# A change to a kernel

A Trainium2 kernel in raw Bass. Each change is traced through the code before it is run; then its result is given, and at the end why.

## The inputs

From the reference program:

~~~python
kernel_name = 'mk_xattn_ffn_d2_seqx_r4_d37f6e'
~~~

The reference program's inputs, by name, type and shape:

~~~text
x: float32 [8, 512, 256]
ctx_1024: float32 [8, 512, 256]
L0_xattn_ig_kernel: float32 [768, 4]
L0_xattn_ig_bias: float32 [4]
L0_xattn_fg_kernel: float32 [768, 4]
L0_xattn_fg_bias: float32 [4]
L0_xattn_outnorm_weight: float32 [4, 64]
L0_ffn_w1: float32 [256, 1024]
L0_ffn_b1: float32 [1024]
L0_ffn_w2: float32 [1024, 256]
L0_ffn_b2: float32 [256]
L1_xattn_W_Query: float32 [256, 1024]
L1_xattn_W_Key: float32 [256, 1024]
L1_xattn_W_Value: float32 [256, 1024]
L1_xattn_W_Output: float32 [1024, 256]
L1_xattn_B_Query: float32 [1024]
L1_xattn_B_Key: float32 [1024]
L1_xattn_B_Value: float32 [1024]
L1_xattn_B_Output: float32 [256]
L1_ffn_gate_w: float32 [8, 256]
L1_ffn_w1: float32 [8, 256, 256]
L1_ffn_w2: float32 [8, 256, 256]
~~~

## The kernel

This version passes the check below. Parts that the changes do not touch are left out, as marked.

~~~python
from contextlib import ExitStack
import concourse.bass as bass
from concourse import mybir
F32 = mybir.dt.float32
BF16 = mybir.dt.bfloat16
I32 = mybir.dt.int32
U32 = mybir.dt.uint32
ALU = mybir.AluOpType
ACT = mybir.ActivationFunctionType
AX = mybir.AxisListType
ds = bass.ds
P = 128
B, S, D = 8, 512, 256
N = B * S
TPB = S // P
NT = N // P
DC = D // P
MH, MD = 4, 64
F = 1024
FC = F // P
# ... lines 21 to 23 left out
CAP = N // E
# ... lines 25 to 30 left out
def sems(ctx, nc, phase, names):
    return {n: ctx.enter_context(nc.semaphore(f"{phase}_{n}")) for n in names.split()}
def wait_apart(eng, sem, value):
    eng.wait_ge(sem, value)
    eng.nop(nofuse=True)
def norm_batch_dve(dve, s, i, x_all, tmp, wait_free):
    for t in range(TPB):
        ins = dve.bn_stats(tmp["stats"][:, t, :], x_all[:, ds(i * TPB + t, 1), :].rearrange("p a d -> p (a d)"))
    ins.then_inc(s["stats"], 1)
    wait_apart(dve, s["stats"], i + 1)
    for t in range(TPB):
        ins = dve.bn_aggr(tmp["mv"][:, t, :], tmp["stats"][:, t, :])
    ins.then_inc(s["mv"], 1)
    dve.wait_ge(s["mv"], i + 1)
    dve.tensor_scalar(tmp["ve"][:, :], tmp["mv"][:, :, 1], LN_EPS, None, ALU.add).then_inc(s["ve"], 1)
    wait_free()
    dve.wait_ge(s["rstd"], i + 1)
    for t in range(TPB):
        ins = dve.tensor_scalar(tmp["xn"][:, t, :], x_all[:, ds(i * TPB + t, 1), :].rearrange("p a d -> p (a d)"),
                                tmp["mv"][:, t, 0:1], tmp["rstd"][:, t:t + 1], ALU.subtract, ALU.mult)
    ins.then_inc(s["xn"], 1)
def norm_batch_pool(pool, s, i, tmp, minus_half):
    wait_apart(pool, s["ve"], i + 1)
    pool.tensor_tensor(tmp["rstd"][:, :], tmp["ve"][:, :], minus_half[:, 0:TPB], ALU.pow).then_inc(s["rstd"], 1)
def norm_tmp(sb, count):
    return [{"stats": sb(f"stats{n}", [P, TPB, 6], F32), "mv": sb(f"mv{n}", [P, TPB, 2], F32),
             "ve": sb(f"ve{n}", [P, TPB], F32), "rstd": sb(f"rstd{n}", [P, TPB], F32),
             "xn": sb(f"xn{n}", [P, TPB, D], F32)} for n in range(count)]
def allocator(ctx, nc, phase):
    def sb(name, shape, dt):
        return ctx.enter_context(nc.sbuf_tensor(f"{phase}_{name}", shape, dt))
    return sb
def setup(nc, c, x, x_all):
    with ExitStack() as ctx:
        s = sems(ctx, nc, "st", "x zero fill")
        with nc.Block() as block:
            @block.sync
            def _(sp):
                xv = x.rearrange("b (t p) d -> p (b t) d", p=P)
                for i in range(B):
                    sp.dma_start(x_all[:, i * TPB:(i + 1) * TPB, :], xv[:, i * TPB:(i + 1) * TPB, :]).then_inc(s["x"], 16)
                sp.wait_ge(s["x"], 16 * B)
# ... lines 73 to 97 left out
def mlstm_gates(nc, c, x_all, xnT_all, ctxT_all, cols, gate_rows, max_rows, ctx_in, ig_kernel, ig_bias, fg_kernel,
# ... lines 99 to 101 left out
    with ExitStack() as ctx:
        sb = allocator(ctx, nc, "mg")
        tmp = norm_tmp(sb, 2)
        ctx_s = sb("ctx", [P, 2, TPB, D], F32)
# ... lines 106 to 111 left out
        ps = ctx.enter_context(nc.psum_tensor("mg_ps", [P, 8, 512], F32))
        XN_BANK, CTX_BANK, GATE_BANK, COL_BANK = 0, 2, 4, 6
        s = sems(ctx, nc, "mg", "w bias wset gw ctx0 ctx1 stats mv ve rstd xn xn_turned ctx_turned xnT ctxT gates own own_stored "
                 "ig_in fg_in rows act_rows cols_ps cols max_stored")
        cv = ctx_in.rearrange("b (t p) d -> b p t d", p=P)
        ident = c["ident"]
        BANKS_FREE = 2
        with nc.Block() as block:
            @block.sync
            def _(sp):
# ... lines 122 to 135 left out
                sp.dma_start(gbias[0:MH, :], ig_bias.rearrange("(h a) -> h a", a=1)).then_inc(s["bias"], 16)
                sp.dma_start(gbias[32:32 + MH, :], fg_bias.rearrange("(h a) -> h a", a=1)).then_inc(s["bias"], 16)
# ... lines 138 to 152 left out
            def _(pool):
                pool.memset(gbias[:, :], 0.0).then_inc(s["wset"], 1)
                with pool.Fori(0, B // 2) as pair:
                    for par in range(2):
                        norm_batch_pool(pool, s, pair * 2 + par, tmp[par], c["minus_half"])
            @block.tensor
            def _(pe):
                def turn(i, par):
                    pe.wait_ge(s["xn"], i + 1)
                    pe.wait_ge(s["xnT"], i)
                    for k in range(DC):
                        for t in range(TPB):
                            ins = pe.transpose(ps[:, XN_BANK + k, P * t:P * t + P],
                                               tmp[par]["xn"][:, t, P * k:P * k + P], ident[:, :])
                    ins.then_inc(s["xn_turned"], 1)
                    pe.wait_ge(s[f"ctx{par}"], 16 * (i // 2 + 1))
                    pe.wait_ge(s["ctxT"], i)
                    for k in range(DC):
                        for t in range(TPB):
                            ins = pe.transpose(ps[:, CTX_BANK + k, P * t:P * t + P], ctx_s[:, par, t, P * k:P * k + P],
                                               ident[:, :])
                    ins.then_inc(s["ctx_turned"], 1)
# ... lines 175 to 201 left out
            def _(act):
                def keep_turned(i):
                    act.wait_ge(s["xn_turned"], i + 1)
                    for k in range(DC):
                        ins = act.copy(xnT_all[:, k, ds(i * S, S)], ps[:, XN_BANK + k, :])
                    ins.then_inc(s["xnT"], 1)
                    act.wait_ge(s["ctx_turned"], i + 1)
                    for k in range(DC):
                        ins = act.copy(ctxT_all[:, k, ds(i * S, S)], ps[:, CTX_BANK + k, :])
                    ins.then_inc(s["ctxT"], 1)
                def keep_gates(i, par):
                    act.wait_ge(s["gates"], i + 1)
                    act.activation(own[:, ds(i, 1), :].rearrange("h a n -> h (a n)"), ps[0:GW, GATE_BANK + par, :],
                                   ACT.Identity, bias=gbias[:, :]).then_inc(s["own"], 1)
                act.wait_ge(s["bias"], 32)
# ... lines 217 to 227 left out
                act.activation(lfg[:, :], efg[:, :], ACT.Ln, bias=1.0).then_inc(s["act_rows"], 1)
# ... lines 229 to 231 left out
            def _(dve):
                dve.sem_inc(s["own"], BANKS_FREE)
# ... lines 234 to 236 left out
                for half in range(2):
# ... lines 238 to 240 left out
                    dve.tensor_tensor(dst[:, DC:2 * DC, :], src[:, DC:2 * DC, :], src[:, 2 * DC:3 * DC, :],
                                      ALU.add).then_inc(s["gw"], 1)
                norm_batch_dve(dve, s, 0, x_all, tmp[0], lambda: None)
                norm_batch_dve(dve, s, 1, x_all, tmp[1], lambda: None)
                with dve.Fori(1, B // 2) as pair:
                    for par in range(2):
                        i = pair * 2 + par
                        norm_batch_dve(dve, s, i, x_all, tmp[par], lambda: dve.wait_ge(s["xn_turned"], i - 1))
# ... lines 249 to 265 left out
def mlstm_mix(nc, c, x_all, xnT_all, ctxT_all, cols, max_rows, ctx_in, outnorm):
    OFF = [0, 512, 896, 1152]
    LEN = [S - P * t for t in range(TPB)]
    PACK = sum(LEN)
    U = MH * B
    with ExitStack() as ctx:
        sb = allocator(ctx, nc, "mm")
# ... lines 273 to 279 left out
        hT = sb("hT", [MD + 1, 2, S], F32)
# ... lines 281 to 284 left out
        ps = ctx.enter_context(nc.psum_tensor("mm_ps", [P, 8, 512], F32))
        M_BANK, C_BANK, H_BANK, TURN_BANK = 0, 2, 5, 7
        s = sems(ctx, nc, "mm", "w ones qkT mrow vaug m_ps d_exp d_masked c_ps c pv hT h_turned hs fin fin_pow out")
# ... lines 288 to 306 left out
        def wait_count(eng, sem, value):
            if not isinstance(value, int) or value > 0:
                eng.wait_ge(sem, value)
        with nc.Block() as block:
            @block.sync
            def _(sp):
                def load(i, par):
                    sp.dma_start(mrow[:, par, :], max_rows[ds(i, 1), :, :].rearrange("a h n -> (a h) n")
                                 ).then_inc(s["mrow"], 16)
                    sp.dma_start(qT[:, par, :, :], xnT_all[:, :, ds(i * S, S)]).then_inc(s["qkT"], 16)
                    sp.dma_start(kT[:, par, :, :], ctxT_all[:, :, ds(i * S, S)]).then_inc(s["qkT"], 16)
                    for t in range(TPB):
                        sp.dma_start(vaug[:, par, t, :, 0:MD], cv[ds(i, 1), :, t, :].rearrange(
                            "a p (h d) -> p (a h) d", h=MH)).then_inc(s["vaug"], 16)
                load(0, 0)
                row = outnorm.rearrange("h d -> (h d)").rearrange("(a n) -> a n", a=1)
                sp.dma_start(w_row[:, :], row.broadcast_to([P, D])).then_inc(s["w"], 16)
                sp.wait_ge(s["pv"], 1)
                load(1, 1)
                with sp.Fori(0, B // 2 - 1) as pair:
                    for par in range(2):
                        i = pair * 2 + par + 2
                        sp.wait_ge(s["pv"], MH * (i - 1) + 1)
                        load(i, par)
            @block.tensor
            def _(pe):
# ... lines 333 to 337 left out
                def turn_head(u, i, par, h):
                    wait_count(pe, s["hs"], u)
                    wait_apart(pe, s["hT"], u + 1)
# ... lines 341 to 344 left out
                def scores(u, i, par, h):
                    pe.wait_ge(s["qkT"], 32 * (i + 1))
                    lo = MD * (h % 2)
                    for t in range(TPB):
                        bank, at = (t, 0) if t < 3 else (2, LEN[2])
# ... lines 350 to 356 left out
                def values(u, i, par, h):
                    pe.wait_ge(s["vaug"], 16 * TPB * (i + 1))
                    wait_count(pe, s["hT"], u - 1)
                    pe.wait_ge(s["c"], u * 3 + 3)
                    for t in range(TPB):
                        ins = pe.matmul(ps[0:MD + 1, H_BANK + h % 2, P * t:S], vaug[:, par, t, h, :],
# ... lines 363 to 374 left out
            def _(act):
                def decay(u, i, par, h):
                    act.wait_ge(s["m_ps"], u + 1)
                    wait_count(act, s["c"], u * 3 - 3)
                    for t in range(TPB):
                        ins = act.activation(Dm[:, h % 2, OFF[t]:OFF[t] + LEN[t]], ps[:, M_BANK + h % 2, P * t:S],
                                             ACT.Exp, scale=-1.0, bias=cols[:, 0, t, ds(u, 1)])
                    ins.then_inc(s["d_exp"], 1)
                def keep_outputs(u, i, par, h):
                    act.wait_ge(s["pv"], u + 1)
                    wait_count(act, s["h_turned"], u - 1)
                    act.copy(hT[:, h % 2, :], ps[0:MD + 1, H_BANK + h % 2, :]).then_inc(s["hT"], 1)
# ... lines 387 to 394 left out
            def _(pool):
# ... lines 396 to 401 left out
                def add_heads(i):
                    wait_apart(pool, s["fin"], 11 * i + 11)
                    pool.tensor_tensor(nrm[:, 7, :], nrm[:, 6, :], c["minus_half"][:, 0:MH * TPB],
# ... lines 405 to 412 left out
                    xv = x_all[:, ds(i * TPB, TPB), :].rearrange("p t (h d) -> p h t d", h=MH)
                    pool.tensor_tensor(xv, xv, hv, ALU.add).then_inc(s["out"], 1)
# ... lines 415 to 425 left out
            def _(dve):
                def weigh(u, i, par, h):
                    dve.wait_ge(s["d_masked"], TPB * (u + 1))
                    wait_count(dve, s["pv"], u - 1)
                    for bank in range(3):
                        dve.wait_ge(s["c_ps"], u * 3 + bank + 1)
                        lo, n = OFF[bank], (LEN[bank] if bank < 2 else LEN[2] + LEN[3])
                        dve.scalar_tensor_tensor(out=C[:, h % 2, lo:lo + n], in0=ps[:, C_BANK + bank, 0:n],
                                                 scalar=MD ** -0.5, in1=Dm[:, h % 2, lo:lo + n],
                                                 op0=ALU.mult, op1=ALU.mult).then_inc(s["c"], 1)
                def keep_head(u, i, par, h):
                    dve.wait_ge(s["h_turned"], u + 1)
                    dve.tensor_copy(hs[:, par, h, :, :], ps[:, TURN_BANK, 0:TPB * (MD + 1)].rearrange(
                        "p (t d) -> p t d", t=TPB)).then_inc(s["hs"], 1)
                def finish_heads(i, par, part):
# ... lines 441 to 443 left out
                    if part == 0:
# ... lines 445 to 450 left out
                        fin(dve.tensor_tensor(n0, n0, cols[:, 1, :, ds(i * MH, MH)].rearrange("p t h -> p h t"),
                                              ALU.max), 2)
                        fin(dve.tensor_scalar(nrm[:, 1, :], nrm[:, 0, :], MIX_EPS, None, ALU.add), 3)
# ... lines 454 to 456 left out
                    elif part == 1:
                        fin(dve.tensor_reduce(nrm[:, 3, :], hw[:, :, :], AX.X, ALU.add), 6)
                        fin(dve.tensor_scalar(nrm[:, 4, :], nrm[:, 3, :], 1.0 / MD, None, ALU.mult), 7)
                        fin(dve.tensor_tensor(hw[:, :, :], hw[:, :, :], wide(4), ALU.subtract), 8)
                    else:
                        fin(dve.tensor_tensor(sq[:, :, :], hw[:, :, :], hw[:, :, :], ALU.mult), 9)
                        fin(dve.tensor_reduce(nrm[:, 5, :], sq[:, :, :], AX.X, ALU.add), 10)
                        fin(dve.tensor_scalar(nrm[:, 6, :], nrm[:, 5, :], 1.0 / MD, MIX_EPS, ALU.mult, ALU.add), 11)
# ... lines 465 to 472 left out
def norm_and_turn(nc, c, phase, x_all, xnT_all, rows=None):
    with ExitStack() as ctx:
        sb = allocator(ctx, nc, phase)
        tmp = norm_tmp(sb, 1)[0]
        ps = ctx.enter_context(nc.psum_tensor(f"{phase}_ps", [P, DC, 512], F32))
        s = sems(ctx, nc, phase, "stats mv ve rstd xn turned out stored")
        FREE_AT_START = "turned stored out".split()
        with nc.Block() as block:
            @block.gpsimd
            def _(pool):
                with pool.Fori(0, B) as i:
                    norm_batch_pool(pool, s, i, tmp, c["minus_half"])
            @block.vector
            def _(dve):
                for name in FREE_AT_START:
                    dve.sem_inc(s[name], 1)
                with dve.Fori(0, B) as i:
                    def wait_free():
                        dve.wait_ge(s["turned"], i + 1)
                        if rows is not None:
                            dve.wait_ge(s["stored"], 16 * i + 1)
                    norm_batch_dve(dve, s, i, x_all, tmp, wait_free)
            @block.tensor
            def _(pe):
                with pe.Fori(0, B) as i:
                    pe.wait_ge(s["xn"], i + 1)
                    pe.wait_ge(s["out"], i + 1)
                    for k in range(DC):
                        for t in range(TPB):
                            ins = pe.transpose(ps[:, k, P * t:P * t + P], tmp["xn"][:, t, P * k:P * k + P],
                                               c["ident"][:, :])
                    ins.then_inc(s["turned"], 1)
            @block.scalar
            def _(act):
                with act.Fori(0, B) as i:
                    act.wait_ge(s["turned"], i + 2)
                    for k in range(DC):
                        ins = act.copy(xnT_all[:, k, ds(i * S, S)], ps[:, k, :])
                    ins.then_inc(s["out"], 1)
            if rows is not None:
                @block.sync
                def _(sp):
                    rv = rows.rearrange("(b t p) d -> b p t d", p=P, t=TPB)
                    with sp.Fori(0, B) as i:
                        sp.wait_ge(s["xn"], i + 1)
                        sp.dma_start(rv[ds(i, 1), :, :, 0:D].rearrange("a p t d -> p (a t) d"),
                                     tmp["xn"][:, :, :]).then_inc(s["stored"], 16)
                    sp.wait_ge(s["stored"], 16 * B + 1)
# ... lines 521 to 534 stand in the diff
                sp.dma_start(w1_s[:, :, :], w1.rearrange("(c p) f -> p c f", p=P)).then_inc(s["w"], 16)
# ... lines 536 to 582 stand in the diff
    F32R = mybir.dt.float32r
    with ExitStack() as ctx:
        sb = allocator(ctx, nc, "at")
        w_next = sb("w_next", [P, 3, DC, P], F32)
        b_next = sb("b_next", [P, 3], F32)
        w_s = sb("w", [P, 3, DC, P], F32)
        b_s = sb("b", [P, 3], F32)
        wo_s = sb("wo", [P, HP, D], F32)
        bo_s = sb("bo", [P, D], F32)
        q2 = sb("q2", [P, 2, 2, S], F32R)
        k_own = sb("k_own", [P, 2, S], F32R)
        k2 = sb("k2", [P, 2, 2, 2, S], F32R)
        vT = sb("vT", [P, S], F32)
        V = sb("V", [P, 2, TPB, P], F32)
        Pr = sb("Pr", [P, 4, S], F32)
        PT = sb("PT", [P, 2, 2, TPB, S], F32)
        oT = sb("oT", [P, S], F32)
        nmax = sb("nmax", [P, 4], F32)
        rsum = sb("rsum", [P, 4], F32)
        rinv = sb("rinv", [P, 4], F32)
        ps = ctx.enter_context(nc.psum_tensor("at_ps", [P, 8, 512], F32))
        S_BANK, T_BANK, A_BANK, O_BANK, Y_BANK = 0, 2, 4, 6, 7
        s = sems(ctx, nc, "at", "w wo bo scaled q_ps qh ql k_ps kh kl k2 v_ps vT vturned V s_ps nmax exp rinv pn t_ps "
                 "pt_v pt_a pv oT y_ps x bo_add")
        w_dram = [W.rearrange("(c p) n -> p c n", p=P) for W in (Wq, Wk, Wv)]
# ... lines 608 to 613 left out
        def every_unit(eng, body, begin_pair=None):
            body(0, 0, first=True)
            with eng.Fori(0, HP - 1) as hp:
                if begin_pair:
                    begin_pair(hp)
                with eng.Fori(0, B // 2 - 1) as pair:
# ... lines 620 to 623 left out
            with eng.Fori(0, B // 2 - 1) as pair:
                body(pair * 2 + (U - B + 1), 1)
                body(pair * 2 + (U - B + 2), 0)
            body(U - 1, 1, last=True)
            body(U, 0, drain=True)
        def wait_turned_copies(eng, u, n):
            eng.wait_ge(s["pt_v"], u * BY_DVE[NBL] + BY_DVE[n])
            if BY_ACT[n]:
                eng.wait_ge(s["pt_a"], u * BY_ACT[NBL] + BY_ACT[n])
        with nc.Block() as block:
            @block.sync
            def _(sp):
                def load_qkv(hp):
                    for k in range(3):
                        sp.dma_start(w_next[:, k, :, :], w_dram[k][:, :, ds(hp * P, P)]).then_inc(s["w"], 16)
                        sp.dma_start(b_next[:, k:k + 1], b_dram[k][:, ds(hp, 1)], allow_slow_non_contiguous=True
# ... lines 640 to 649 left out
                sp.dma_start(bo_s[:, :], Bo.rearrange("(a d) -> a d", a=1).broadcast_to([P, D])).then_inc(s["bo"], 16)
                double_keys(0, 0)
                def body(u, par, first=False, last=False, switch=None, drain=False):
                    if drain or last:
# ... lines 654 to 660 left out
            def _(pe):
                def project(u, k):
                    src = xnT_all if k == 0 else ctxT_all
# ... lines 664 to 671 left out
                    for d in range(DC):
                        ins = pe.matmul(ps[:, A_BANK + k % 2, :], w_s[:, k, d, :], src[:, d, ds(b * S, S)],
                                        start=d == 0, stop=d == DC - 1)
                    ins.then_inc(s[("q_ps", "k_ps", "v_ps")[k]], 1)
                def turn_values(u):
                    pe.wait_ge(s["vT"], u + 1)
                    pe.wait_ge(s["kl"], u + 1)
                    for t in range(TPB):
                        ins = pe.transpose(ps[:, A_BANK + 1, P * t:P * t + P], vT[:, P * t:P * t + P], c["ident"][:, :])
                    ins.then_inc(s["vturned"], 1)
                def score(u, par, j, first):
                    if j >= 2 or not first:
# ... lines 684 to 692 left out
                def turn(u, j, first=False):
                    pe.wait_ge(s["pn"], NBL * u + j + 1)
                    if j >= 2:
                        wait_turned_copies(pe, u, j - 1)
                    elif not first:
                        wait_turned_copies(pe, u - 1, NBL - 1 + j)
                    for t in range(TPB):
                        ins = pe.transpose(ps[:, T_BANK + j % 2, P * t:P * t + P], Pr[:, j % 4, P * t:P * t + P],
                                           c["ident"][:, :])
                    ins.then_inc(s["t_ps"], 1)
# ... lines 703 to 712 left out
                def output(u, half):
# ... lines 714 to 716 left out
                    for t in (2 * half, 2 * half + 1):
                        ins = pe.matmul(ps[:, Y_BANK - half, D * (t % 2):D * (t % 2) + D], oT[:, P * t:P * t + P],
                                        wo_s[:, ds(u // B, 1), :].rearrange("p a d -> p (a d)"), start=True, stop=True)
                    ins.then_inc(s["y_ps"], 1)
                def body(u, par, first=False, last=False, switch=None, drain=False):
                    for j in range(NBL):
                        if not drain:
                            score(u, par, j, first)
                        if j >= 2 and not drain:
                            turn(u, j - 2, first)
                        if j < 2 and not first:
                            turn(u - 1, NBL - 2 + j)
                        if j < 3 and not last and not drain:
                            project(u + 1, j)
                        if j in (3, 4) and not first:
                            weigh_values(u - 1, 1 - par, j - 3)
                        if j == 5 and not last and not drain:
                            turn_values(u + 1)
                        if j in (6, 7) and not first:
# ... lines 736 to 741 left out
            def _(act):
                def queries(u, par):
                    act.wait_ge(s["q_ps"], u + 1)
                    for h in range(2):
                        own = slice(AD * h, AD * h + AD)
                        ins = act.activation(q2[own, par, h, :], ps[own, A_BANK, :], ACT.Identity, bias=b_s[own, 0:1])
# ... lines 748 to 754 left out
                def values(u):
                    act.wait_ge(s["v_ps"], u + 1)
                    act.wait_ge(s["vturned"], u)
                    act.activation(vT[:, :], ps[:, A_BANK, :], ACT.Identity, bias=b_s[:, 2:3]).then_inc(s["vT"], 1)
                def body(u, par, first=False, last=False, switch=None, drain=False):
                    ahead = not last and not drain
                    for j in range(NBL):
                        if not drain:
# ... lines 763 to 765 left out
                            act.activation(Pr[:, j % 4, :], ps[:, S_BANK + j % 2, :], ACT.Exp,
                                           bias=nmax[:, j % 4:j % 4 + 1], accum_out=rsum[:, j % 4:j % 4 + 1]
# ... lines 768 to 774 left out
                        if j == 5 and not first:
                            act.wait_ge(s["pv"], u)
                            act.copy(oT[:, :], ps[:, O_BANK, :]).then_inc(s["oT"], 1)
# ... lines 778 to 789 left out
            def _(pool):
                def body(u, par, first=False, last=False, switch=None, drain=False):
                    if drain:
                        return
                    for j in range(NBL):
                        wait_apart(pool, s["rinv"], NBL * u + j + 1)
                        pool.tensor_scalar(Pr[:, j % 4, :], Pr[:, j % 4, :], rinv[:, j % 4:j % 4 + 1], 1.0,
                                           ALU.mult, ALU.mult).then_inc(s["pn"], 1)
                every_unit(pool, body)
            @block.vector
            def _(dve):
# ... lines 801 to 808 left out
                def keys(u):
                    dve.wait_ge(s["kh"], u + 1)
                    dve.scalar_tensor_tensor(out=k_own[:, 1, :], in0=ps[:, A_BANK + 1, :], scalar=b_s[:, 1:2],
                                             in1=k_own[:, 0, :], op0=ALU.add, op1=ALU.subtract).then_inc(s["kl"], 1)
# ... lines 813 to 830 left out
                def add_out(u, half):
                    dve.wait_ge(s["y_ps"], 2 * u + half + 1)
                    xv = x_all[:, ds((u % B) * TPB + 2 * half, 2), :].rearrange("p t d -> p (t d)")
                    dve.tensor_tensor(xv, ps[:, Y_BANK - half, :], xv, ALU.add).then_inc(s["x"], 1)
# ... lines 835 to 840 left out
                def body(u, par, first=False, last=False, switch=None, drain=False):
                    ahead = not last and not drain
# ... lines 843 to 874 left out
                with dve.Fori(0, NT) as t:
                    xv = x_all[:, ds(t, 1), :].rearrange("p a d -> p (a d)")
                    dve.tensor_tensor(xv, xv, bo_s[:, :], ALU.add).then_inc(s["bo_add"], 1)
def router(nc, c, xnT_all, gate_w, rows, prob, final, idx_get, idx_put, valid):
    with ExitStack() as ctx:
        sb = allocator(ctx, nc, "ro")
# ... lines 881 to 887 left out
        before = sb("before", [P, NT, E], F32)
# ... lines 889 to 897 left out
        step = sb("step", [P, E], F32)
# ... lines 899 to 911 left out
        ps = ctx.enter_context(nc.psum_tensor("ro_ps", [P, 4, 512], F32))
        s = sems(ctx, nc, "ro", "gw gT_ps gT l_ps lT lt_ps lg v ones_mm pre_mm prob exp slot_ps built")
# ... lines 914 to 921 left out
        FREE_AT_START = "lT lg".split()
        with nc.Block() as block:
            @block.sync
            def _(sp):
                sp.dma_start(gw[:, :], gate_w).then_inc(s["gw"], 16)
                sp.wait_ge(s["prob"], 1)
                with nc.allow_non_contiguous_dma("8 probabilities per row"):
                    sp.dma_start(rows.rearrange("(t p) d -> p t d", p=P)[:, :, D:ROW], prob[:, :, :]).then_inc(s["gw"], 16)
                sp.wait_ge(s["gw"], 32)
            @block.scalar
            def _(act):
                act.wait_ge(s["v"], 2)
                act.activation(flat(lg), flat(lg), ACT.Exp).then_inc(s["exp"], 1)
# ... lines 935 to 969 left out
            def _(dve):
                for name in FREE_AT_START:
                    dve.sem_inc(s[name], 1)
# ... lines 973 to 1079 left out
def experts(nc, c, rows, ysum, w1, w2, idx_get, idx_put, valid):
    EC = EF // P
    with ExitStack() as ctx:
        sb = allocator(ctx, nc, "ex")
# ... lines 1084 to 1091 left out
        hT = sb("hT", [P, EC, CAP], F32)
        y = sb("y", [P, 2, CT, D], F32)
        ps = ctx.enter_context(nc.psum_tensor("ex_ps", [P, 8, 512], F32))
        W_BANK, X_BANK, H_BANK, Y_BANK = 0, 2, 4, 6
        s = sems(ctx, nc, "ex", "w0 w1 ix ix_put got0 got1 w_ps wT x_ps xT sc h_ps hT y_ps y put landed")
# ... lines 1097 to 1106 left out
        with nc.Block() as block:
            @block.sync
            def _(sp):
                def load(e, par):
                    sp.dma_start(w1_in[:, par, :, :], w1[ds(e, 1)].rearrange("a (c p) d -> p (a c) d", p=P)
                                 ).then_inc(s[f"w{par}"], 16)
                    sp.dma_start(w2_in[:, par, :, :], w2[ds(e, 1)].rearrange("a (c p) f -> p (a c) f", p=P)
                                 ).then_inc(s[f"w{par}"], 16)
                load(0, 0)
                load(1, 1)
                with sp.Fori(1, E // 2) as pair:
                    for par in range(2):
                        e = pair * 2 + par
                        sp.wait_ge(s["w_ps"], 2 * (e - 1))
                        load(e, par)
            @block.gpsimd
            def _(pool):
# ... lines 1124 to 1135 left out
                def step(e, par):
                    if not is_last(e):
                        gather(e + 1, 1 - par)
                    if not is_first(e):
                        wait_apart(pool, s["put"], 16 * CT * e)
                    pool.sem_inc(s["landed"], 1)
                    pool.tensor_copy(ix[:, par, 1, :], idx_put[:, ds(e, 1), :].rearrange("p a t -> p (a t)")
                                     ).then_inc(s["ix_put"], 1)
                    wait_apart(pool, s["ix_put"], e + 1)
                    wait_apart(pool, s["y"], e + 1)
                    for t in range(CT):
                        pool.indirect_dma_start(
                            out=ysum, out_offset=bass.IndirectOffsetOnAxis(ap=ix[:, par, 1, t:t + 1], axis=0),
                            in_=y[:, par, t, :], in_offset=None, compute_op=ALU.add).then_inc(s["put"], 16)
                gather(0, 0)
                every_expert(pool, step)
                pool.wait_ge(s["put"], 16 * CT * E)
            @block.tensor
            def _(pe):
                def turn_weights(e, par):
# ... lines 1156 to 1158 left out
                    for k in range(DC):
                        for f in range(EC):
                            ins = pe.transpose(ps[:, W_BANK, (k * EC + f) * P:(k * EC + f + 1) * P],
                                               w1_in[:, par, f, P * k:P * k + P], c["ident"][:, :])
                    ins.then_inc(s["w_ps"], 1)
                    for f in range(EC):
                        for k in range(DC):
                            ins = pe.transpose(ps[:, W_BANK + 1, (f * DC + k) * P:(f * DC + k + 1) * P],
                                               w2_in[:, par, k, P * f:P * f + P], c["ident"][:, :])
                    ins.then_inc(s["w_ps"], 1)
                def turn_tokens(e, par):
# ... lines 1170 to 1172 left out
                    for k in range(DC):
                        for t in range(CT):
                            ins = pe.transpose(ps[:, X_BANK + k, P * t:P * t + P], xg[:, par, t, P * k:P * k + P],
                                               c["ident"][:, :])
                    ins.then_inc(s["x_ps"], 1)
                def step(e, par):
                    pe.wait_ge(s["wT"], 2 * e + 2)
                    pe.wait_ge(s["xT"], e + 1)
                    for f in range(EC):
                        for k in range(DC):
                            ins = pe.matmul(ps[:, H_BANK + f, :], w1T[:, par, k, P * f:P * f + P], xT[:, par, k, :],
# ... lines 1184 to 1187 left out
                    pe.wait_ge(s["hT"], EC * (e + 1))
                    if not is_first(e):
                        pe.wait_ge(s["y"], e)
                    for t in range(CT):
                        for f in range(EC):
                            ins = pe.matmul(ps[:, Y_BANK + t // 2, D * (t % 2):D * (t % 2) + D],
                                            hT[:, f, P * t:P * t + P], w2T[:, par, f, :], start=f == 0,
                                            stop=f == EC - 1)
                    ins.then_inc(s["y_ps"], 1)
# ... lines 1197 to 1200 left out
                every_expert(pe, step)
            @block.scalar
            def _(act):
                def keep_tokens(e, par):
                    act.wait_ge(s["x_ps"], e + 1)
                    for k in range(DC):
                        ins = act.copy(xT[:, par, k, :], ps[:, X_BANK + k, :])
                    ins.then_inc(s["xT"], 1)
                def step(e, par):
                    if not is_first(e):
                        act.wait_ge(s["y_ps"], e)
                    for f in range(EC):
                        act.wait_ge(s["h_ps"], EC * e + f + 1)
                        act.activation(hT[:, f, :], ps[:, H_BANK + f, :], ACT.Gelu).then_inc(s["hT"], 1)
                    if not is_last(e):
                        keep_tokens(e + 1, 1 - par)
                keep_tokens(0, 0)
                every_expert(act, step)
            @block.vector
            def _(dve):
# ... lines 1221 to 1227 left out
                def step(e, par):
                    if not is_last(e):
                        keep_weights(e + 1, 1 - par)
                    if not is_first(e):
                        dve.wait_ge(s["y"], e)
                    dve.wait_ge(s[f"got{par}"], 16 * CT * (e // 2 + 1))
                    dve.tensor_tensor(sc[:, :], xg[:, par, :, ds(e + D, 1)].rearrange("p t a -> p (t a)"),
                                      valid[:, ds(e, 1), :].rearrange("p a t -> p (a t)"), ALU.mult
                                      ).then_inc(s["sc"], 1)
                    dve.wait_ge(s["sc"], e + 1)
                    dve.wait_ge(s["y_ps"], e + 1)
                    if not is_first(e):
                        dve.wait_ge(s["landed"], e)
                    for t in range(CT):
                        ins = dve.tensor_scalar(y[:, par, t, :],
                                                ps[:, Y_BANK + t // 2, D * (t % 2):D * (t % 2) + D],
                                                sc[:, t:t + 1], None, ALU.mult)
                    ins.then_inc(s["y"], 1)
                keep_weights(0, 0)
                every_expert(dve, step)
def clear_sum(nc, ysum):
    with ExitStack() as ctx:
        z = ctx.enter_context(nc.sbuf_tensor("cl_z", [P, D], F32))
        s = sems(ctx, nc, "cl", "z out")
# ... lines 1252 to 1254 left out
            def _(dve):
                dve.memset(z[:, :], 0.0).then_inc(s["z"], 1)
            @block.sync
            def _(sp):
                sp.wait_ge(s["z"], 1)
                yv = ysum.rearrange("(t p) d -> t p d", p=P)
                for t in range(R):
                    sp.dma_start(yv[t], z[:, :]).then_inc(s["out"], 16)
                sp.wait_ge(s["out"], 16 * R)
def finish(nc, x_all, ysum, out):
    with ExitStack() as ctx:
        y = ctx.enter_context(nc.sbuf_tensor("fi_y", [P, 2, TPB, D], F32))
        s = sems(ctx, nc, "fi", "y0 y1 sum out")
        yv = ysum[0:N, :].rearrange("(t p) d -> p t d", p=P)
        ov = out.rearrange("b (t p) d -> p (b t) d", p=P)
        with nc.Block() as block:
            @block.sync
            def _(sp):
                for i in range(B):
                    if i >= 2:
                        sp.wait_ge(s["sum"], i - 1)
                    sp.dma_start(y[:, i % 2, :, :], yv[:, i * TPB:(i + 1) * TPB, :]).then_inc(s[f"y{i % 2}"], 16)
            @block.vector
            def _(dve):
                for i in range(B):
                    dve.wait_ge(s[f"y{i % 2}"], 16 * (i // 2 + 1))
                    xv = x_all[:, i * TPB:(i + 1) * TPB, :]
                    dve.tensor_tensor(xv, xv, y[:, i % 2, :, :], ALU.add).then_inc(s["sum"], 1)
            @block.scalar
            def _(act):
                for i in range(B):
                    act.wait_ge(s["sum"], i + 1)
                    act.dma_start(ov[:, i * TPB:(i + 1) * TPB, :], x_all[:, i * TPB:(i + 1) * TPB, :]).then_inc(s["out"], 16)
                act.wait_ge(s["out"], 16 * B)
def build(nc, a, rows, ysum, gate_rows, max_rows, out):
    with ExitStack() as ctx:
        sb = allocator(ctx, nc, "k")
        x_all = sb("x", [P, NT, D], F32)
        c = {"ident": sb("ident", [P, P], F32), "sel": sb("sel", [MH, MH, P], F32), "lower": sb("lower", [P, P], F32),
             "lower_bf": sb("lower_bf", [P, P], BF16), "ones_row": sb("ones_row", [P, S], F32),
             "ones_bf": sb("ones_bf", [P, P], BF16), "minus_half": sb("minus_half", [P, 16], F32),
             "earlier": sb("earlier", [P, E, E], F32), "slot": sb("slot", [P, P], F32), "part": sb("part", [P, 1], F32),
             "tile_no": sb("tile_no", [P, NT], F32), "spare": sb("spare", [P, 1], F32)}
        setup(nc, c, a["x"], x_all)
        with nc.Block() as block:
            @block.vector
            def _(dve):
                dve.tensor_copy(c["lower_bf"][:, :], c["lower"][:, :])
        with ExitStack() as mid:
            sbm = allocator(mid, nc, "m")
            ctxT_all = sbm("ctxT", [P, DC, N], F32)
            xnT_all = sbm("xnT", [P, DC, N], F32)
            with ExitStack() as mix:
                cols = allocator(mix, nc, "mx")("cols", [P, 2, TPB, MH * B], F32)
                mlstm_gates(nc, c, x_all, xnT_all, ctxT_all, cols, gate_rows, max_rows, a["ctx_1024"],
                            a["L0_xattn_ig_kernel"], a["L0_xattn_ig_bias"], a["L0_xattn_fg_kernel"],
# ... lines 1311 to 1319 stand in the diff
        clear_sum(nc, ysum)
        prob = sb("prob", [P, NT, E], F32)
        final = sb("final", [P, NT, E], F32)
        idx_get = sb("idx_get", [P, E, CT], I32)
        idx_put = sb("idx_put", [P, E, CT], I32)
        valid = sb("valid", [P, E, CT], F32)
        with ExitStack() as mid:
            xnT_all = allocator(mid, nc, "r")("xnT", [P, DC, N], F32)
            norm_and_turn(nc, c, "n3", x_all, xnT_all, rows)
            router(nc, c, xnT_all, a["L1_ffn_gate_w"], rows, prob, final, idx_get, idx_put, valid)
        experts(nc, c, rows, ysum, a["L1_ffn_w1"], a["L1_ffn_w2"], idx_get, idx_put, valid)
        finish(nc, x_all, ysum, out)
_INS = ["x", "ctx_1024", "L0_xattn_ig_kernel", "L0_xattn_ig_bias", "L0_xattn_fg_kernel", "L0_xattn_fg_bias",
        "L0_xattn_outnorm_weight", "L0_ffn_w1", "L0_ffn_b1", "L0_ffn_w2", "L0_ffn_b2", "L1_xattn_W_Query",
        "L1_xattn_W_Key", "L1_xattn_W_Value", "L1_xattn_W_Output", "L1_xattn_B_Query", "L1_xattn_B_Key",
        "L1_xattn_B_Value", "L1_xattn_B_Output", "L1_ffn_gate_w", "L1_ffn_w1", "L1_ffn_w2"]
def kernel(**inputs):
    import numpy as np
    import concourse.bacc as bacc
    from concourse.bass_utils import run_bass_kernel_spmd as run
    nc = bacc.Bacc("TRN2", target_bir_lowering=False, num_devices=1)
    arrays, aps = {}, {}
    for name in _INS:
        arr = np.ascontiguousarray(inputs[name])
        arrays[f"in_{name}"] = arr
        aps[name] = nc.dram_tensor(f"in_{name}", arr.shape, mybir.dt.from_np(arr.dtype), kind="ExternalInput").ap()
    rows = nc.dram_tensor("rows", (N, ROW), F32, kind="Internal").ap()
    ysum = nc.dram_tensor("ysum", (N + SPARE, D), F32, kind="Internal").ap()
    out = nc.dram_tensor("out_0", (B, S, D), F32, kind="ExternalOutput").ap()
    gate_rows = nc.dram_tensor("gate_rows", (2, B, MH, S), F32, kind="Internal").ap()
    max_rows = nc.dram_tensor("max_rows", (B, MH, S), F32, kind="Internal").ap()
# ... lines 1351 to 1353 left out
~~~

## The check

Each version is built for the chip and then run in the instruction-level simulator with its race detector on. The run must end, and the outputs must be finite and agree with the reference within bounds. A version can fail by a data race, a semaphore race, a deadlock, NaN or inf, wrong values, a read of memory that it has not written, or a refusal by the build. The simulator fills memory that was never written with NaN and refuses most reads of bytes that still belong to an earlier tile.

## Change 1, to the kernel above

~~~diff
--- before.py
+++ after.py
@@ -521,14 +521,24 @@
 def mlp(nc, c, x_all, xnT_all, w1, b1, w2, b2):
     with ExitStack() as ctx:
         sb = allocator(ctx, nc, "mlp")
+        tmp_in, tmp_out = norm_tmp(sb, 2)
         w1_s = sb("w1", [P, DC, F], F32)
         w2_s = sb("w2", [P, FC, D], F32)
         b1_s = sb("b1", [P, FC], F32)
         b2_s = sb("b2", [P, D], F32)
         hT = sb("hT", [P, FC, S], F32)
         ps = ctx.enter_context(nc.psum_tensor("mlp_ps", [P, 8, 512], F32))
+        H_BANK, Y_BANK, TURN_BANK = 0, 4, 6
+        YB = TPB // 2
         s = sems(ctx, nc, "mlp", "w h_ps hT y_ps y b")
-        FREE_AT_START = "y y_ps".split()
+        s_in = sems(ctx, nc, "mli", "stats mv ve rstd xn turned out")
+        s_out = sems(ctx, nc, "mlo", "stats mv ve rstd xn turned out")
+        FREE_AT_START = [s["y"], s["y_ps"], s_in["turned"], s_out["turned"], s_out["out"]]
+        def every_row(eng, step):
+            step(0, first=True)
+            with eng.Fori(1, B - 1) as i:
+                step(i)
+            step(B - 1, last=True)
         with nc.Block() as block:
             @block.sync
             def _(sp):
@@ -536,47 +546,96 @@
                 sp.dma_start(w2_s[:, :, :], w2.rearrange("(c p) d -> p c d", p=P)).then_inc(s["w"], 16)
                 sp.dma_start(b1_s[:, :], b1.rearrange("(c p) -> p c", p=P), allow_slow_non_contiguous=True).then_inc(s["w"], 16)
                 sp.dma_start(b2_s[:, :], b2.rearrange("(a d) -> a d", a=1).broadcast_to([P, D])).then_inc(s["w"], 16)
+            @block.gpsimd
+            def _(pool):
+                def step(i, first=False, last=False):
+                    if not last:
+                        norm_batch_pool(pool, s_in, i + 1, tmp_in, c["minus_half"])
+                    norm_batch_pool(pool, s_out, i, tmp_out, c["minus_half"])
+                norm_batch_pool(pool, s_in, 0, tmp_in, c["minus_half"])
+                every_row(pool, step)
             @block.tensor
             def _(pe):
-                pe.wait_ge(s["w"], 64)
-                with pe.Fori(0, B) as i:
+                def turn(sn, i, tmp):
+                    pe.wait_ge(sn["xn"], i + 1)
+                    for k in range(DC):
+                        for t in range(TPB):
+                            ins = pe.transpose(ps[:, TURN_BANK + k, P * t:P * t + P], tmp["xn"][:, t, P * k:P * k + P],
+                                               c["ident"][:, :])
+                    ins.then_inc(sn["turned"], 1)
+                def step(i, first=False, last=False):
+                    pe.wait_ge(s_in["out"], i + 1)
                     for f in range(FC):
                         if f >= 4:
                             pe.wait_ge(s["hT"], FC * i + f - 3)
                         for k in range(DC):
-                            ins = pe.matmul(ps[:, f % 4, :], w1_s[:, k, P * f:P * f + P], xnT_all[:, k, ds(i * S, S)],
-                                            start=k == 0, stop=k == DC - 1)
+                            ins = pe.matmul(ps[:, H_BANK + f % 4, :], w1_s[:, k, P * f:P * f + P],
+                                            xnT_all[:, k, ds(i * S, S)], start=k == 0, stop=k == DC - 1)
                         ins.then_inc(s["h_ps"], 1)
-                    pe.wait_ge(s["y"], TPB * i + 1)
+                    if not last:
+                        pe.wait_ge(s_out["out"], i + (1 if first else 0))
+                        turn(s_in, i + 1, tmp_in)
+                    pe.wait_ge(s["y"], YB * i + 1)
                     pe.wait_ge(s["hT"], FC * i + FC)
                     for t in range(TPB):
                         for f in range(FC):
-                            ins = pe.matmul(ps[:, 4 + t, 0:D], hT[:, f, P * t:P * t + P], w2_s[:, f, :],
-                                            start=f == 0, stop=f == FC - 1)
-                        ins.then_inc(s["y_ps"], 1)
+                            ins = pe.matmul(ps[:, Y_BANK + t // 2, D * (t % 2):D * (t % 2) + D],
+                                            hT[:, f, P * t:P * t + P], w2_s[:, f, :], start=f == 0, stop=f == FC - 1)
+                        if t % 2:
+                            ins.then_inc(s["y_ps"], 1)
+                    if not first:
+                        if not last:
+                            pe.wait_ge(s_in["out"], i + 2)
+                        turn(s_out, i - 1, tmp_out)
+                turn(s_in, 0, tmp_in)
+                pe.wait_ge(s["w"], 64)
+                every_row(pe, step)
+                pe.wait_ge(s_out["out"], B)
+                turn(s_out, B - 1, tmp_out)
             @block.scalar
             def _(act):
-                act.wait_ge(s["w"], 64)
-                with act.Fori(0, B) as i:
-                    act.wait_ge(s["y_ps"], TPB * i + 1)
+                def keep_turned(sn, i):
+                    act.wait_ge(sn["turned"], i + 2)
+                    for k in range(DC):
+                        ins = act.copy(xnT_all[:, k, ds(i * S, S)], ps[:, TURN_BANK + k, :])
+                    ins.then_inc(sn["out"], 1)
+                def step(i, first=False, last=False):
+                    act.wait_ge(s["y_ps"], YB * i + 1)
                     for f in range(FC):
                         act.wait_ge(s["h_ps"], FC * i + f + 1)
-                        act.activation(hT[:, f, :], ps[:, f % 4, :], ACT.Gelu, bias=b1_s[:, f:f + 1]).then_inc(s["hT"], 1)
+                        act.activation(hT[:, f, :], ps[:, H_BANK + f % 4, :], ACT.Gelu, bias=b1_s[:, f:f + 1]
+                                       ).then_inc(s["hT"], 1)
+                    if not last:
+                        keep_turned(s_in, i + 1)
+                    if not first:
+                        keep_turned(s_out, i - 1)
+                keep_turned(s_in, 0)
+                act.wait_ge(s["w"], 64)
+                every_row(act, step)
+                keep_turned(s_out, B - 1)
             @block.vector
             def _(dve):
-                for name in FREE_AT_START:
-                    dve.sem_inc(s[name], 1)
-                dve.wait_ge(s["w"], 64)
-                with dve.Fori(0, B) as i:
-                    for t in range(TPB):
-                        dve.wait_ge(s["y_ps"], TPB * i + t + 2)
-                        xv = x_all[:, ds(i * TPB + t, 1), :].rearrange("p a d -> p (a d)")
-                        dve.tensor_tensor(xv, ps[:, 4 + t, 0:D], xv, ALU.add).then_inc(s["y"], 1)
-                    dve.wait_ge(s["y"], TPB * i + TPB + 1)
+                for sem in FREE_AT_START:
+                    dve.sem_inc(sem, 1)
+                def norm(sn, i, tmp):
+                    norm_batch_dve(dve, sn, i, x_all, tmp, lambda: dve.wait_ge(sn["turned"], i + 1))
+                def step(i, first=False, last=False):
+                    if not last:
+                        norm(s_in, i + 1, tmp_in)
+                    for bank in range(YB):
+                        dve.wait_ge(s["y_ps"], YB * i + bank + 2)
+                        xv = x_all[:, ds(i * TPB + 2 * bank, 2), :].rearrange("p t d -> p (t d)")
+                        dve.tensor_tensor(xv, ps[:, Y_BANK + bank, :], xv, ALU.add).then_inc(s["y"], 1)
+                    dve.wait_ge(s["y"], YB * i + YB + 1)
                     for t in range(TPB):
                         xv = x_all[:, ds(i * TPB + t, 1), :].rearrange("p a d -> p (a d)")
                         ins = dve.tensor_tensor(xv, xv, b2_s[:, :], ALU.add)
                     ins.then_inc(s["b"], 1)
+                    wait_apart(dve, s["b"], i + 1)
+                    norm(s_out, i, tmp_out)
+                norm(s_in, 0, tmp_in)
+                dve.wait_ge(s["w"], 64)
+                every_row(dve, step)
 def attention(nc, c, x_all, xnT_all, ctxT_all, Wq, Wk, Wv, Wo, Bq, Bk, Bv, Bo):
     U = HP * B
     NBL = 2 * TPB
@@ -1311,9 +1370,7 @@
                             a["L0_xattn_fg_bias"])
                 mlstm_mix(nc, c, x_all, xnT_all, ctxT_all, cols, max_rows, a["ctx_1024"],
                           a["L0_xattn_outnorm_weight"])
-            norm_and_turn(nc, c, "n1", x_all, xnT_all)
             mlp(nc, c, x_all, xnT_all, a["L0_ffn_w1"], a["L0_ffn_b1"], a["L0_ffn_w2"], a["L0_ffn_b2"])
-            norm_and_turn(nc, c, "n2", x_all, xnT_all)
             attention(nc, c, x_all, xnT_all, ctxT_all, a["L1_xattn_W_Query"], a["L1_xattn_W_Key"],
                       a["L1_xattn_W_Value"], a["L1_xattn_W_Output"], a["L1_xattn_B_Query"], a["L1_xattn_B_Key"],
                       a["L1_xattn_B_Value"], a["L1_xattn_B_Output"])
~~~

### Trace

1. The diff, in order.
 - `mlp` gains `tmp_in, tmp_out = norm_tmp(sb, 2)`, under names `mlp_stats0` to `mlp_xn1`.
 - PSUM is renamed: H_BANK 0 (banks 0-3), Y_BANK 4 (now 4-5), TURN_BANK 6 (6-7). YB = 2.
 - New semaphore sets `mli` and `mlo`, seven each. `FREE_AT_START` now holds y, y_ps, in.turned, out.turned and out.out.
 - `every_row` runs step 0, a loop over 1..6, then step 7.
 - A gpsimd block computes both rstd streams.
 - PE gains `turn`. The Y matmuls pack two t per bank, with one y_ps increment per bank.
 - ACT gains `keep_turned` for both streams, into `xnT_all`.
 - DVE gains `norm`. Its residual adds are 512 wide.
 - The calls `norm_and_turn` "n1" and "n2" are removed.

2. Allocation and names. Each tmp holds 4 KiB of xn plus about 150 bytes, so the growth is some 8.3 KiB per partition. x_all, xnT_all and ctxT_all take 32 KiB each, and mlp's own weights and hT about 33 KiB, so a close sum is not needed. The PSUM tensor keeps its 8 banks, and 0-3, 4-5 and 6-7 are disjoint. `norm_tmp` returns a list of two, so the unpacking works. The phase has 20 semaphores, of the 256 on the core, of which some are reserved.

3. Start values. DVE runs `dve.sem_inc(sem, 1)` five times before `norm(s_in, 0, tmp_in)`. Can another engine's increment come first and meet a wait meant for these? PE's first increment of in.turned follows `pe.wait_ge(sn["xn"], 1)`, which DVE raises after all five. Increments of y_ps come later on PE. ACT's first out.out increment follows out.turned >= 2, which needs out.xn. All are ordered behind the sem_incs. in.out starts at 0, and its uses must match that.

4. In stream, counts. turn(s_in, j) takes turned to j+2, and `keep_turned` waits `i + 2`, the same value. keep_in(j) takes in.out to j+1. PE step i waits `s_in["out"], i + 1`, which is keep_in(i). DVE `norm(s_in, i+1)` waits in.turned >= i+2, which is turn_in(i), so tmp_in's xn is free. For j=0 the wait is 1, met by the sem_inc.

5. Out stream, counts. turn(s_out, j) takes turned to j+2. norm_out(j) waits turned >= j+1, which is turn_out(j-1). keep_out(j) takes out.out to j+2, because of the initial 1.

6. Turn banks 6-7, used alternately by both streams. PE order and guards:
 - Prologue: turn_in(0).
 - Step 0: in.out >= 1 frees the banks, out.out >= 1 is the initial value, then turn_in(1).
 - Step 1: in.out >= 2 (keep_in(1)), out.out >= 1, turn_in(2). Then in.out >= 3 and turn_out(0).
 - Step 2: out.out >= 2 is keep_out(0), turn_in(3). Then in.out >= 4, turn_out(1).
 - Step 6: out.out >= 6 is keep_out(4), turn_in(7). Then in.out >= 8 is keep_in(7), turn_out(5).
 - Step 7: no turn_in, so both the out.out wait and the in.out >= i+2 wait are skipped before turn_out(6).
 - Epilogue: out.out >= 8 is keep_out(6), turn_out(7).

7. Does turn_out(6) in step 7 overwrite banks that keep_out(5) still reads? keep_out(5) stands at the end of ACT step 6. PE step 7 passes `pe.wait_ge(s["hT"], FC * i + FC)`, that is 64, before its Y matmuls and turn_out(6). The hT increments 57..64 are on gelus in ACT step 7, after keep_out(5) in the queue. The Trainium skill's PSUM page says ScalarE's queue is strict FIFO and that an engine-attached increment fires on completion. Eight full activations, each waiting on PE, separate the last copy from increment 64. The suspicion closes at that hT wait.

8. The H banks. f >= 4 waits hT >= 8i+f-3: at f=4, 8i+1 means gelu 0 has read bank 0. The next step's f=0..3 reuse banks last read by gelus 4..7, covered by the earlier hT >= 8i+8. hT as a buffer: ACT step i waits y_ps >= 2i+1. The initial 1 plus two per step gives 2i+1 once step i-1's last Y matmul is done.

9. The Y banks. t=0 writes bank 4 columns 0-255 and t=1 columns 256-511; t=2 and t=3 do the same in bank 5. Does `start` for t=1 destroy t=0's result? The skill's PSUM page states that first_mm clears bits, not data, and the t=0 group has already accumulated all eight f. It closes. `if t % 2` increments after t=1 and t=3, so y_ps reaches 2i+2 and 2i+3, and DVE waits `YB * i + bank + 2`, the same numbers. DVE reads bank 4 while PE writes bank 5, so no bank collision. PE's reuse waits y >= 2i+1, two increments per step plus the initial one. DVE's view `ds(i*TPB + 2*bank, 2)` is tiles 4i, 4i+1 then 4i+2, 4i+3, with columns in the order (t d), matching the bank.

10. DVE hazards. The b2 add reads x tiles just written: `dve.wait_ge(s["y"], YB * i + YB + 1)` is 2i+3, all of step i's adds. Then `wait_apart(dve, s["b"], i + 1)` precedes norm_out's bn_stats, so the statistics see the finished row. norm_in(i+1) reads tiles of row i+1, which step i never writes. Inside each norm the stats, mv and rstd reads each have their wait, and the two streams use separate tmps and semaphores. One stream's next rstd write follows its ve increment, queued after the xn operations that read the old rstd. DVE waits w >= 64 (four DMAs of 16) before b2_s is used.

11. `xnT_all` holds both meanings. keep_in(i) fills columns of row i, and PE step i multiplies them. keep_out(i) overwrites the same columns; it follows turn_out(i), issued by PE in step i+1 or the epilogue, after step i's matmuls. Matmuls complete in program order by the skill's TensorE page, so the WAR holds. Attention then gets the post-mlp normalised rows 0..7, as n2 gave, and the old n1 content has its replacement before each read.

12. Deadlock? Pool's order is in 0, then (in i+1, out i), ending out 7; DVE's is identical. For middle trip i=3:
 - PE: H(3), out.out >= 3 (keep_out(1), ACT step 2), turn_in(4).
 - turn_in(4) needs norm_in(4), at the start of DVE step 3, after norm_out(2).
 - norm_out(2) needs out.turned >= 3, which is turn_out(1) in PE step 2. All earlier.
 - ACT gelus of step 3 need only H(3) and y_ps >= 7.
 - PE Y(3), then in.out >= 5 from keep_in(4), which needs turn_in(4), already issued.
 - turn_out(2) uses norm_out(2). DVE adds, b2, norm_out(3) wait out.turned >= 4, from turn_out(2). ACT keep_out(2) follows.
 
 There is no cycle. In step 0 DVE's norm_out(0) needs turned >= 1, the sem_inc. At the end turn_out(7) needs xn 8, DVE's last act, and keep_out(7) waits 9, exactly reached.

13. Operands. Pool touches only SBUF (`ve`, `rstd`, `minus_half`), PE transposes fp32 into an fp32 bank, and DVE adds have one PSUM input. PE and ACT both start work before w >= 64, but only turn(s_in, 0) and its copy, which need `ident` and no weights; the weight users come after that wait.

14. Weighing. No fault was found. The riskiest new access is turn_out(6) into banks 6-7 in the last step, where the explicit waits drop out; `pe.wait_ge(s["hT"], FC * i + FC)` with value 64 orders it behind keep_out(5) through ACT's queue. The remaining doubt is whether some ordering by queue is judged differently by the detector. The forecast is a pass.

Verdict before the run: it passes the check (chance of passing: 90 in 100).

### Result

The version passed the check.

## Why change 1 passed

A near version failed with a data race:

~~~text
PsumBankConflict: PSUM bank conflict (core 0): DVE READ(mlp_ps) and the earlier PE WRITE(mlp_ps) both use PSUM bank 4, partitions 0-31, and nothing orders them: the earlier instruction is PE instruction #632 and engine DVE is only synchronized with PE instructions through #624.
Prior Instruction I-2516 :  PE Matmult out=[dt.float32@mlp_ps_set+2304:[[4096, 128], [1, 256]]] in=[dt.float32@mlp_w2_set+1792:[[2048, 128], [1, 256]], dt.float32@mlp_hT_set+3712:[[4096, 128], [1, 128]]] start_tensor_calc=False stop_tensor_calc=True tile_size=(128, 128) tile_position=(0, 0)  update:S[mlp_y_ps]++1
[cut]
~~~

From that version to this one:

~~~diff
--- before.py
+++ after.py
@@ -530,4 +530,5 @@
         ps = ctx.enter_context(nc.psum_tensor("mlp_ps", [P, 8, 512], F32))
         H_BANK, Y_BANK, TURN_BANK = 0, 4, 6
+        YB = TPB // 2
         s = sems(ctx, nc, "mlp", "w h_ps hT y_ps y b")
         s_in = sems(ctx, nc, "mli", "stats mv ve rstd xn turned out")
@@ -575,5 +576,5 @@
                         pe.wait_ge(s_out["out"], i + (1 if first else 0))
                         turn(s_in, i + 1, tmp_in)
-                    pe.wait_ge(s["y"], TPB * i + 1)
+                    pe.wait_ge(s["y"], YB * i + 1)
                     pe.wait_ge(s["hT"], FC * i + FC)
                     for t in range(TPB):
@@ -581,5 +582,6 @@
                             ins = pe.matmul(ps[:, Y_BANK + t // 2, D * (t % 2):D * (t % 2) + D],
                                             hT[:, f, P * t:P * t + P], w2_s[:, f, :], start=f == 0, stop=f == FC - 1)
-                        ins.then_inc(s["y_ps"], 1)
+                        if t % 2:
+                            ins.then_inc(s["y_ps"], 1)
                     if not first:
                         if not last:
@@ -599,5 +601,5 @@
                     ins.then_inc(sn["out"], 1)
                 def step(i, first=False, last=False):
-                    act.wait_ge(s["y_ps"], TPB * i + 1)
+                    act.wait_ge(s["y_ps"], YB * i + 1)
                     for f in range(FC):
                         act.wait_ge(s["h_ps"], FC * i + f + 1)
@@ -621,10 +623,9 @@
                     if not last:
                         norm(s_in, i + 1, tmp_in)
-                    for t in range(TPB):
-                        dve.wait_ge(s["y_ps"], TPB * i + t + 2)
-                        xv = x_all[:, ds(i * TPB + t, 1), :].rearrange("p a d -> p (a d)")
-                        dve.tensor_tensor(xv, ps[:, Y_BANK + t // 2, D * (t % 2):D * (t % 2) + D], xv, ALU.add
-                                          ).then_inc(s["y"], 1)
-                    dve.wait_ge(s["y"], TPB * i + TPB + 1)
+                    for bank in range(YB):
+                        dve.wait_ge(s["y_ps"], YB * i + bank + 2)
+                        xv = x_all[:, ds(i * TPB + 2 * bank, 2), :].rearrange("p t d -> p (t d)")
+                        dve.tensor_tensor(xv, ps[:, Y_BANK + bank, :], xv, ALU.add).then_inc(s["y"], 1)
+                    dve.wait_ge(s["y"], YB * i + YB + 1)
                     for t in range(TPB):
                         xv = x_all[:, ds(i * TPB + t, 1), :].rearrange("p a d -> p (a d)")
~~~

The easiest place to break is the Y banks. Two token tiles now share one bank: t=0 takes columns 0-255 of bank 4 and t=1 takes columns 256-511.

The near version incremented y_ps after every t. DVE could therefore read the t=0 half while PE still wrote the t=1 half. Its message shows this. The PE write is at `mlp_ps_set+2304`, which is 4*512+256: bank 4, t=1. The operands at w2 offset 1792 (7*256) and hT offset 3712 (7*512+128) make it f=7. DVE was synchronized only through #624, eight matmuls before #632, so likely the last one of t=0. Disjoint columns did not help, because the message names bank and partitions. The Trainium skill's PSUM page gives the same bank-and-quadrant rule for the chip.

The passing version has `if t % 2:` before `ins.then_inc(s["y_ps"], 1)`, so a count means a finished bank. DVE waits `YB * i + bank + 2` and reads all of `ps[:, Y_BANK + bank, :]`. PE's reuse wait, ACT's y_ps wait and DVE's y wait are rescaled to YB, two increments per row. While DVE reads bank 4, PE may write only bank 5 or banks outside the Y pair, until y reaches YB*i+1 for the next row.

The trace in hindsight. The forecast was right. Step 9 decided it: it recounted y_ps as 2i+2 and 2i+3, matched them to DVE's waits and closed the bank collision that the near version met. Steps 6, 7 and 12 cover the other real risk, the shared TURN_BANK, and their counts hold: out.out reaches 6 by keep_out(4) and 8 by keep_out(6), and hT reaches 64 after the last gelu. The weighing names turn_out(6) as riskiest rather than the Y banks, but step 9 had closed those. Its doubt about how the detector judges order through ACT's queue is settled for the simulator: the hT wait was accepted. A chip run was not run. No step rested on left-out lines.

To carry over. When a change packs two matmul results into one PSUM bank and quadrant, check that the count which releases the reader is reached only after the last write there, and, where the increments go from one per tile to one per bank, that every wait on that count, and on the reader's own count, is rescaled from tiles to banks.
